# A change to a kernel

A Trainium2 kernel in raw Bass. Each change is traced through the code before it is run; then its result is given, and at the end why.

## The inputs

The reference program's inputs, by name, type and shape:

~~~text
x: float32 [16, 112, 256]
ctx_1024: float32 [16, 375, 256]
L0_xattn_w_q: float32 [256, 256]
L0_xattn_b_q: float32 [256]
L0_xattn_w_kv: float32 [256, 512]
L0_xattn_b_kv: float32 [512]
L0_xattn_w_out: float32 [256, 256]
L0_xattn_b_out: float32 [256]
L0_ffn_gW1: float32 [256, 256]
L0_ffn_gb1: float32 [256]
L0_ffn_gW2: float32 [8, 256]
L0_ffn_gb2: float32 [8]
L0_ffn_eW1: float32 [8, 1024, 256]
L0_ffn_eb1: float32 [8, 1024]
L0_ffn_eW2: float32 [8, 256, 1024]
L0_ffn_eb2: float32 [8, 256]
~~~

## The kernel

This version passes the check below. Parts that the changes do not touch are left out, as marked.

~~~python
from contextlib import ExitStack
import concourse.bass as bass
from concourse import mybir
F32 = mybir.dt.float32
F32R = mybir.dt.float32r
BF16 = mybir.dt.bfloat16
I32 = mybir.dt.int32
ALU = mybir.AluOpType
ACT = mybir.ActivationFunctionType
AX_X = mybir.AxisListType.X
P = 128
B, NQ, C = 16, 112, 256
NKV = 375
KVE = NKV + 1
KVP = 384
CH = KVP // P
CHROWS = [P, P, NKV - 2 * P]
H, D = 16, 16
HH = H // 2
HQ = H // 4
SCALE = float(D) ** -0.5
# ... lines 22 to 27 stand in the diff
PAT = NQ // 16
DFF, E = 1024, 8
IT = C // P
OT = DFF // P
GB = 4
NG = B // GB
# ... lines 34 to 36 left out
QROWS = 6 * D
SROWS = QROWS + 2
class Batch:
    def __init__(self, c, i=None):
        self.c, self.i = c, i
    def __add__(self, n):
        return Batch(self.c + n, self.i)
# ... lines 44 to 49 stand in the diff
    def times(self, per, more=0, of=B):
        if self.i is None:
            return min(per * self.c + more, per * of)
        return self.i * (2 * per) + (per * self.c + more)
    def uses(self, per):
# ... lines 55 to 67 stand in the diff
            step(Batch(s, i))
    for s in range(LOOP_STEP + 2 * LOOPS, LAST_STEP + 1):
        step(Batch(s))
def need(eng, sem, value):
    if isinstance(value, int) and value <= 0:
        return
    eng.wait_ge(sem, value)
def build(nc, x, ctx_t, wq, wk, wv, wo, bo, gw1, small, gb2, w1, eb, w2, out):
    with ExitStack() as stack:
        def psum(name, shape, dt=F32):
            return stack.enter_context(nc.psum_tensor(name, shape, dt))
        def sem(name):
            return stack.enter_context(nc.semaphore(name))
# ... lines 81 to 88 left out
            def take(self, name, shape, dt):
                t = nc.alloc_sbuf_tensor_at(name, shape, dt, offset=self.at)
                self.at += (size(shape, dt) + 31) // 32 * 32
                assert self.at <= self.end, (name, self.at, self.end)
                return t
# ... lines 94 to 102 left out
        w_raw = nc.alloc_sbuf_tensor_at("w_raw", [P, 2, IT, 512], F32, offset=start)
# ... lines 104 to 113 left out
        keep = Region(ffn.at, nc.sbuf_usable_end)
        ident = keep.take("ident", [P, P], F32)
        ident_b = keep.take("ident_b", [P, P], BF16)
        ident_e = keep.take("ident_e", [E, E], F32)
        small_sb = keep.take("small_sb", [P, 8 + 2 * E], F32)
        bq_sb, bk_sb, bv_sb, gb1_sb = (small_sb[:, 2 * n:2 * n + 2] for n in range(4))
        gw2_sb = small_sb[:, 8:8 + 2 * E].rearrange("p (k e) -> p k e", k=2)
# ... lines 121 to 134 stand in the diff
        front = Region(at_w2, at_w1)
        k_f32 = front.take("k_f32", [P, 2, KVE], F32)
        k_rest = front.take("k_rest", [P, 2, KVE], F32)
        k_parts = front.take("k_parts", [P, 3, 2, KVP], BF16)
# ... lines 139 to 144 left out
        x_mid = front.take("x_mid", [NQ, 2, C], F32)
        main = Region(at_main, ffn.at)
        w_f32 = main.take("w_f32", [P, 5, IT, C], F32)
        w_high = main.take("w_high", [P, 5, IT, C], F32R)
        w_low = main.take("w_low", [P, 5, IT, C], F32R)
        x_all = main.take("x_all", [NQ, B, C], F32)
# ... lines 151 to 153 left out
        k_stack = main.take("k_stack", [P, 2, H, KVP], BF16)
        at_ctx = main.at
        c_raw = main.take("c_raw", [P, 2, IT, KVE], F32)
        c_high = main.take("c_high", [P, 2, IT, KVE], F32R)
        c_low = main.take("c_low", [P, 2, IT, KVE], F32R)
        bias_row = main.take("bias_row", [NQ, C], F32)
        bo_row = main.take("bo_row", [NQ, C], F32)
        bv_wide = main.take("bv_wide", [P, 2, NQ], F32)
# ... lines 162 to 167 left out
        pre = Region(at_w1, at_main)
        xq = pre.take("xq", [NQ, 2, GB, C], F32)
        xqt_high = pre.take("xqt_high", [P, 2, IT, GW], F32R)
        xqt_low = pre.take("xqt_low", [P, 2, IT, GW], F32R)
# ... lines 172 to 177 stand in the diff
        q_dram = nc.dram_tensor("q_dram", [B, 3, D, H * NQ], BF16, kind="Internal").ap()
        xmid_dram = nc.dram_tensor("xmid_dram", [T, C], F32, kind="Internal").ap()
# ... lines 180 to 185 left out
        ps_q = banks[:, 4:6, :]
        ps_o = banks[:, 6, :]
        ps_w = banks[:, 7, :]
        x_loaded = [sem(f"x_loaded{g}") for g in range(NG)]
        w_loaded = [sem(f"w_loaded{n}") for n in range(5)]
        small_loaded = sem("small_loaded")
        ones_set, zero_set, ident_set = sem("ones_set"), sem("zero_set"), sem("ident_set")
        minus_set = sem("minus_set")
        stack_set, pad_set = sem("stack_set"), sem("pad_set")
        w_high_done = sem("w_high_done")
        w_low_done = [sem(f"w_low_done{n}") for n in range(5)]
        bv_wide_done, bias_mm, bias_done = sem("bv_wide_done"), sem("bias_mm"), sem("bias_done")
        q_stat, q_aggr, q_norm = sem("q_stat"), sem("q_aggr"), sem("q_norm")
        root_set, eps_added, bits_halved, root_done = sem("root_set"), sem("eps_added"), sem("bits_halved"), sem("root_done")
        q_tr, q_xhigh, q_xlow, q_mm = sem("q_tr"), sem("q_xhigh"), sem("q_xlow"), sem("q_mm")
        q_evac, qr_done, q2_done, q3_done = sem("q_evac"), sem("qr_done"), sem("q2_done"), sem("q3_done")
        q_stored = [sem(f"q_stored{g}") for g in range(NG)]
        c_loaded = [sem("c_loaded0"), sem("c_loaded1")]
        c_high_done, c_low_done = sem("c_high_done"), sem("c_low_done")
        k_mm, v_mm, k_evac, v_evac = sem("k_mm"), sem("v_mm"), sem("k_evac"), sem("v_evac")
        kr_done, k2_done, k3_done = sem("kr_done"), sem("k2_done"), sem("k3_done")
        k_stored = sem("k_stored")
        stack_loaded = [[sem(f"stack_loaded{s}{h}") for h in range(2)] for s in range(2)]
# ... lines 209 to 215 left out
        xb_done, xmid_done, stat_done, aggr_done = (
            sem("xb_done"), sem("xmid_done"), sem("stat_done"), sem("aggr_done"))
# ... lines 218 to 225 left out
        raw_loaded = [sem("raw_loaded0"), sem("raw_loaded1")]
# ... lines 227 to 243 left out
        def _(sp):
            def load_x(g):
                sp.dma_start(x_all[:, GB * g:GB * g + GB, :],
# ... lines 247 to 257 stand in the diff
                need(sp, c_high_done, b.times(1, -1))
# ... lines 259 to 277 stand in the diff
                need(sp, sc_mm, b.times(12, -24 + 6 * (h + 1)))
                cols = slice(h * HH * NQ, (h + 1) * HH * NQ)
                q = q_dram[b.times(1)] if b.i is None else q_dram[bass.ds(b.times(1), 1)].rearrange("a p d t -> (a p) d t")
                for row, part, reps in ((0, 0, 3), (3 * D, 1, 2), (5 * D, 2, 1)):
                    src = q[part:part + 1, :, cols].to_broadcast([reps, D, HH * NQ])
                    sp.dma_start(q_stack[row:row + reps * D, b.slot, cols], src).then_inc(stack_loaded[b.slot][h], 16)
            def load_keys(b, h):
                need(sp, k_stored, b.times(16, 16))
                need(sp, sc_mm, b.times(12, -24 + 6 * (h + 1)))
                k = k_dram[b.slot]
                for row, parts in ((0, 3), (3 * D, 2), (5 * D, 1)):
                    sp.dma_start(
                        k_stack[row:row + parts * D, b.slot, h * HH:(h + 1) * HH, :].rearrange("p h t -> p (h t)"),
                        k[0:parts, :, h * HH * KVP:(h + 1) * HH * KVP].rearrange("p d t -> (p d) t"),
                    ).then_inc(stack_loaded[b.slot][h], 16)
            def load_maxima(b, h):
# ... lines 294 to 299 stand in the diff
                    need(sp, xmid_done, b.times(1, 1))
                    dst = xmid_dram.rearrange("(b q) c -> b q c", q=NQ)
                    dst = dst[b.times(1)] if b.i is None else dst[bass.ds(b.times(1), 1)].rearrange("a q c -> (a q) c")
                    sp.dma_start(dst, x_mid[:, b.slot, :]).then_inc(xmid_stored[b.slot], 16)
                b = s + 1
                if b.exists:
                    load_queries(b, 1)
                    load_keys(b, 1)
                if s.exists:
                    load_maxima(s, 1)
# ... lines 310 to 326 stand in the diff
            sp.dma_start(eb_sb[:, 0:DFF + C], eb).then_inc(eb_loaded, 16)
            sp.dma_start(eb_sb[:, DFF + C:GCOLS], ident_e[:]).then_inc(eb_loaded, 16)
            def load_raw(freed, slot, src):
                sp.wait_ge(wl_done, freed)
                sp.dma_start(w_raw[:, slot], src).then_inc(raw_loaded[slot], 16)
# ... lines 332 to 345 left out
            for s in range(2):
                sp.wait_ge(xmid_stored[s], 16 * B // 2)
# ... lines 348 to 361 left out
        def _(pool):
            pool.memset(c_raw[:, :, :, NKV:KVE], 0.0).then_inc(pad_set, 1)
# ... lines 364 to 370 left out
            pool.memset(magic[:], MAGIC)
            pool.memset(one_half[:], 1.5).then_inc(root_set, 1)
            pool.wait_ge(root_set, 1)
# ... lines 374 to 418 stand in the diff
                        pool.wait_ge(bias_done, 1)
                    need(pool, xmid_done, b.times(1, 0))
# ... lines 421 to 435 stand in the diff
            for s in range(2):
                low_part(s + 1, s, lambda part: w1_parts[:, s, part])
            pool.wait_ge(y_loaded, 16)
            pool.wait_ge(gates_loaded, 16 * PAT)
            for n in range(TT // PAT):
                rows = slice(n * PAT, (n + 1) * PAT)
                pool.tensor_tensor(y[:, rows, :], y[:, rows, :], gates[:, :, 0:C], ALU.add).then_inc(y_ready, 1)
# ... lines 443 to 449 left out
        @block.scalar
        def _(act):
# ... lines 452 to 473 stand in the diff
                for m in range(2):
                    act.wait_ge(q_mm, 2 * g + m + 1)
                    ps = ps_q[:, m, 0:GW].rearrange("p (b t) -> p b t", b=GB)
# ... lines 477 to 488 stand in the diff
                need(act, sc_mm, b.times(12, u + 1))
                need(act, pv_mm, b.times(4, -4 + u // CH + 1))
                act.activation(probs[:, u // CH, u % CH], ps_sc[:, u % 2, 0:HQ * NQ], ACT.Exp,
                               scale=SCALE).then_inc(exp_done, 1)
            def key_evac(b, m):
                if b.exists:
                    need(act, k_mm, b.times(2, m + 1))
                    need(act, kr_done, b.times(1, 0))
                    need(act, k_stored, b.times(16))
                    act.activation(k_f32[:, m, :], ps_w[:, 0:KVE], ACT.Identity, bias=bk_sb[:, m:m + 1])
                    act.activation(k_parts[:, 0, m, 0:KVE], ps_w[:, 0:KVE], ACT.Identity, bias=bk_sb[:, m:m + 1])\
                        .then_inc(k_evac, 1)
            def value_evac(b, c):
                if b.exists:
# ... lines 503 to 505 left out
                    act.activation(v_ones[0:n, b.slot, c, :, 0:D],
                                   ps_w[0:n, 0:C].rearrange("p (h d) -> p h d", h=H), ACT.Copy).then_inc(v_evac, 1)
            def max_copy(b, h):
                if b.exists:
                    need(act, max_tr, b.times(2, h + 1))
                    need(act, max_loaded[h], b.times(16))
                    act.activation(max_rows[:, h, :], ps_max_t, ACT.Copy).then_inc(max_copied, 1)
            def step(s):
                old, last, nxt, new = s + -2, s + -1, s + 1, s + 3
# ... lines 515 to 517 left out
                if last.exists:
                    need(act, pv_mm, last.times(4, 4))
                    need(act, o_tr, last.times(1))
                    act.activation(o_full[:], ps_o[:, 0:4 * NQ], ACT.Copy).then_inc(o_copied, 1)
# ... lines 522 to 529 left out
                exp(s, 3)
                value_evac(nxt, 1)
# ... lines 532 to 541 stand in the diff
                        .then_inc(ot_high_done, 1)
                exp(s, 6)
# ... lines 544 to 546 left out
                key_evac(new, 0)
                exp(s, 9)
                exp(s, 10)
# ... lines 550 to 556 stand in the diff
            for s in range(2):
                high_part(16, s, w1_parts[:, s, 0])
            for g in range(NG):
                for m in range(2):
                    n = 2 * g + m
                    act.wait_ge(g_mm, n + 1)
                    need(act, g_part, n - 1)
                    act.activation(g_relu[:, m, :], banks[:, m, 0:GW], ACT.Relu, bias=gb1_sb[:, m:m + 1])\
                        .then_inc(g_relu_done, 1)
            act.wait_ge(g_gate_mm, 1)
            act.activation(gate_t[:], banks[0:E, 2, 0:NQ], ACT.Identity, bias=gb2_sb[:, 0:1], scale=1.0 / B)\
                .then_inc(g_t_done, 1)
            for n in range(3):
                cols = slice(512 * n, min(512 * (n + 1), GCOLS))
                act.wait_ge(g_exp_mm, n + 1)
                act.activation(g_row[:, cols], banks[0:NQ, 3 + n, 0:cols.stop - cols.start], ACT.Copy)\
# ... lines 573 to 588 left out
            with act.Fori(2, L2P) as ep:
                act.wait_ge(z2_mm, ep * TT - TT)
                for c in range(L2C):
                    high_part(ep * 32 + 16 * (E + c // 2 + 1), c % 2,
# ... lines 593 to 636 stand in the diff
                dve.tensor_copy(q_parts[:, g % 2, 1], q_rest[:]).then_inc(q2_done, 1)
# ... lines 638 to 652 stand in the diff
                    dve.tensor_reduce(maxima[:, b.slot, 2 * k:2 * k + 2], ps_max[k % 2][0:NQ, :, 0:NKV], AX_X, ALU.max)\
                        .then_inc(max_red, 1)
            def max_first(b, h):
                if b.exists:
                    need(dve, max_red, b.times(8, 4 * h + 4))
                    need(dve, max_tr, b.times(2, h - 1))
                    dve.tensor_copy(max_parts[:, h, 0, :], maxima[:, b.slot, HH * h:HH * h + HH]).then_inc(m1_done, 1)
            def max_second(b, h):
                if b.exists:
                    need(dve, m1_done, b.times(2, h + 1))
                    dve.tensor_tensor(max_parts[:, h, 1, :], maxima[:, b.slot, HH * h:HH * h + HH],
                                      max_parts[:, h, 0, :], ALU.subtract).then_inc(m2_done, 1)
            def step(s):
                old, last, nxt, new = s + -2, s + -1, s + 1, s + 2
# ... lines 667 to 673 stand in the diff
                if old.exists:
                    need(dve, xt_high_done, old.times(1, 1))
                    at = old.times(NQ)
                    cols = slice(at, at + NQ) if old.i is None else bass.ds(at, NQ)
                    dve.tensor_tensor(xt_parts[:, 1, :, cols], ps_w[:, 0:2 * NQ].rearrange("p (a t) -> p a t", a=2),
                                      xt_parts[:, 0, :, cols], ALU.subtract).then_inc(xt_low_done, 1)
                reduce_max(nxt, 1)
                if last.exists:
                    need(dve, o_tr, last.times(1, 1))
                    sums = ps_o[0:NQ, :].rearrange("p (h w) -> p h w", w=VW)
                    dve.reciprocal(recip[:], sums[:, :, D]).then_inc(recip_done, 1)
# ... lines 685 to 693 stand in the diff
                max_second(nxt, 0)
                reduce_max(nxt, 4)
                if last.exists:
                    need(dve, ot_high_done, last.times(1, 1))
                    dve.tensor_tensor(ot_low[:], ps_w[:, 0:2 * NQ].rearrange("p (a t) -> p a t", a=2), ot_high[:],
                                      ALU.subtract).then_inc(ot_low_done, 1)
                if last.exists:
                    need(dve, out_mm, last.times(1, 1))
                    need(dve, xb_done, last.times(1, 1))
                    need(dve, xmid_stored[last.slot], last.uses(16) + -16)
                    dve.tensor_tensor(x_mid[:, last.slot, :], ps_w[0:NQ, 0:C], x_bias[:], ALU.add).then_inc(xmid_done, 1)
# ... lines 705 to 720 stand in the diff
                    dve.tensor_reduce(h_sums[:, m, g, :], g_relu[:, m, :].rearrange("p (b t) -> p t b", b=GB),
                                      AX_X, ALU.add).then_inc(g_part, 1)
            dve.wait_ge(g_part, 2 * NG)
            dve.tensor_reduce(h_sum[:], h_sums[:].rearrange("p m g t -> p m t g"), AX_X, ALU.add).then_inc(g_sum, 1)
            dve.wait_ge(gates_loaded, 16 * PAT)
            def add_first(e, s, t):
# ... lines 727 to 729 left out
                dve.scalar_tensor_tensor(out=acc[:, t, 512 * s:512 * s + 512], in0=banks[:, t % NB1, :],
                                         scalar=gate_col, in1=acc[:, t, 512 * s:512 * s + 512],
                                         op0=ALU.mult, op1=ALU.add).then_inc(acc_done, 1)
# ... lines 733 to 741 left out
            def add_second(ep, t):
                dve.wait_ge(z2_mm, ep * TT + (t + 1))
                for k in range(2):
# ... lines 745 to 748 left out
                    dve.scalar_tensor_tensor(out=y[:, t, :], in0=banks[:, t % 2, C * k:C * k + C], scalar=gate_col,
                                             in1=y[:, t, :], op0=ALU.mult, op1=ALU.add).then_inc(y_done, 1)
            def hidden_low(t):
                dve.wait_ge(h_high_done, t + 1)
                ps = banks[:, 4 + 2 * (t % 2):6 + 2 * (t % 2), :].rearrange("p k n -> p (k n)")
                dve.scalar_tensor_tensor(out=h_low[:, t].rearrange("p k n -> p (k n)"), in0=ps, scalar=0.0,
                                         in1=h_high[:, t].rearrange("p k n -> p (k n)"),
                                         op0=ALU.max, op1=ALU.subtract).then_inc(h_low_done, 1)
# ... lines 757 to 766 left out
        def _(pe):
            pe.wait_ge(ident_set, 3)
            xqt, w_part = (xqt_high, xqt_low), (w_high, w_low)
            def query_transpose(g):
                pe.wait_ge(q_norm, GB * (g + 1))
                need(pe, q_xlow, g - 1)
                for j in range(GB):
                    for k in range(IT):
# ... lines 775 to 806 stand in the diff
                    return
                if m == 0:
                    need(pe, c_low_done, b.times(1, 1))
                    need(pe, xmid_done, b.times(1, -3))
                    if b.i is None and b.c < 4:
                        need(pe, v_evac, b.times(3, -3))
                else:
                    need(pe, k_evac, b.times(2, 1))
                three(pe, ps_w[:, 0:KVE], lambda a, k: w_part[a][:, WK, k, P * m:P * m + P],
                      lambda a, k: c_part[a][:, b.slot, k, :], IT).then_inc(k_mm, 1)
# ... lines 817 to 915 left out
            def step(s):
                old, last, nxt, new = s + -2, s + -1, s + 1, s + 3
                scores(s, 0)
                max_transpose(s, 1)
                weigh_values(last, 3)
                max_scores(nxt, 0)
                value_project(nxt, 0)
                scores(s, 1)
                max_scores(nxt, 1)
                token_transpose(old)
                scores(s, 2)
                output_transpose(last)
                scores(s, 3)
                max_scores(nxt, 2)
                value_project(nxt, 1)
                scores(s, 4)
                max_scores(nxt, 3)
                value_project(nxt, 2)
                scores(s, 5)
                weigh_values(s, 0)
                max_scores(nxt, 4)
                output_back(last)
                scores(s, 6)
                max_transpose(nxt, 0)
                weigh_values(s, 1)
                scores(s, 7)
                output_project(last)
                max_scores(nxt, 5)
                scores(s, 8)
                max_scores(nxt, 6)
                key_project(new, 0)
                scores(s, 9)
                weigh_values(s, 2)
                scores(s, 10)
# ... lines 950 to 956 stand in the diff
                    need(pe, g_relu_done, n - 1)
                    if n == 0:
                        pe.wait_ge(xt_low_done, B)
                    three(pe, banks[:, m, 0:GW], lambda a, k: w_part[a][:, GW1, k, P * m:P * m + P],
                          lambda a, k: xt_parts[:, a, k, GW * g:GW * g + GW], IT).then_inc(g_mm, 1)
# ... lines 962 to 972 left out
            def first_layer(e, s, t, first):
# ... lines 974 to 977 left out
                three(pe, banks[:, t % NB1, :], lambda a, k: xt_parts[:, a, k, P * t:P * t + P],
                      lambda a, k: w1_parts[:, s, a, k, :], IT).then_inc(z1_mm, 1)
# ... lines 980 to 1038 left out
        "wq": tiles(a(L0_xattn_w_q)[:, order]), "wk": tiles(w_kv[:, :C][:, order]),
        "wv": tiles(w_kv[:, C:]), "wo": tiles(a(L0_xattn_w_out)), "bo": a(L0_xattn_b_out).reshape(1, C),
        "gw1": tiles(a(L0_ffn_gW1).T), "gb2": a(L0_ffn_gb2).reshape(E, 1),
# ... lines 1042 to 1056 left out
~~~

## The check

Each version is built for the chip and then run in the instruction-level simulator with its race detector on. The run must end, and the outputs must be finite and agree with the reference within bounds. A version can fail by a data race, a semaphore race, a deadlock, NaN or inf, wrong values, a read of memory that it has not written, or a refusal by the build. The simulator fills memory that was never written with NaN and refuses most reads of bytes that still belong to an earlier tile.

## Change 1, to the kernel above

~~~diff
--- before.py
+++ after.py
@@ -22,6 +22,7 @@
 EPS = 1e-5
 MAGIC = 0x5EF759DF
 ROOT_STEPS = 3
+ROOTS = 2
 ROOT_OPS = 1 + 4 * ROOT_STEPS
 T = B * NQ
 TT = T // P
@@ -44,6 +45,8 @@
     @property
     def exists(self):
         return self.i is not None or 0 <= self.c < B
+    def exists_from(self, first):
+        return self.exists and (self.i is not None or self.c >= first)
     @property
     def slot(self):
         return self.c % 2
@@ -55,13 +58,10 @@
         if self.i is None:
             return per * (self.c // 2 + 1)
         return self.i * per + per * (self.c // 2 + 1)
-FIRST_STEP, LOOP_STEP, LOOPS, LAST_STEP = -3, 2, 5, 17
-def steps(eng, step, query_group):
-    for g in range(NG):
-        query_group(g)
-        if g < 2:
-            step(Batch(FIRST_STEP + g))
-    for s in range(FIRST_STEP + 2, LOOP_STEP):
+FIRST_STEP, LOOP_STEP, LOOPS, LAST_STEP = -1, 2, 5, 17
+EARLY = FIRST_STEP + 3
+def steps(eng, step):
+    for s in range(FIRST_STEP, LOOP_STEP):
         step(Batch(s))
     with eng.Fori(0, LOOPS) as i:
         for s in range(LOOP_STEP, LOOP_STEP + 2):
@@ -121,14 +121,14 @@
         gb2_sb = keep.take("gb2_sb", [E, 1], F32)
         gate_t = keep.take("gate_t", [E, NQ], F32)
         max_rows = keep.take("max_rows", [D, 2, NQ], BF16)
-        stats = keep.take("stats", [NQ, GB, 6], F32)
-        mean_var = keep.take("mean_var", [NQ, GB, 2], F32)
-        half_var = keep.take("half_var", [NQ, GB], F32)
-        magic = keep.take("magic", [NQ, GB], I32)
-        one_half = keep.take("one_half", [NQ, GB], F32)
-        half_bits = keep.take("half_bits", [NQ, GB], I32)
-        root_tmp = keep.take("root_tmp", [NQ, GB], F32)
-        rstd = keep.take("rstd", [NQ, GB], F32)
+        stats = keep.take("stats", [NQ, 6], F32)
+        mean_var = keep.take("mean_var", [NQ, B, 2], F32)
+        half_var = keep.take("half_var", [NQ, B], F32)
+        magic = keep.take("magic", [NQ, B], I32)
+        one_half = keep.take("one_half", [NQ, B], F32)
+        half_bits = keep.take("half_bits", [NQ, B], I32)
+        root_tmp = keep.take("root_tmp", [NQ, B], F32)
+        rstd = keep.take("rstd", [NQ, B], F32)
         maxima = keep.take("maxima", [NQ, 2, H], F32)
         max_parts = keep.take("max_parts", [NQ, 2, 2, HH], BF16)
         recip = keep.take("recip", [NQ, H], F32)
@@ -172,6 +172,7 @@
         q_f32 = pre.take("q_f32", [P, 2, GB, 2, NQ], F32)
         q_parts = pre.take("q_parts", [P, 2, 3, GB, 2, NQ], BF16)
         q_rest = pre.take("q_rest", [P, GB, 2, NQ], F32)
+        q_stats = pre.take("q_stats", [NQ, B, 6], F32)
         minus_ones = pre.take("minus_ones", [P, 2 * 2 * H * KVP // P], BF16)
         WQ, WK, WV, WO, GW1 = range(5)
         k_dram = nc.dram_tensor("k_dram", [2, 3, D, H * KVP], BF16, kind="Internal").ap()
@@ -247,11 +248,6 @@
                              x[GB * g:GB * g + GB].rearrange("b q c -> q b c")).then_inc(x_loaded[g], 16)
             def load_w(n, w):
                 sp.dma_start(w_f32[:, n], w).then_inc(w_loaded[n], 16)
-            load_x(0)
-            load_w(WQ, wq)
-            sp.dma_start(small_sb[:], small).then_inc(small_loaded, 16)
-            load_x(1)
-            load_w(WK, wk)
             def load_context(b):
                 if not b.exists:
                     return
@@ -259,19 +255,6 @@
                 need(sp, c_low_done, b.times(1, -1))
                 dram = ctx_t[:, b.times(1), :, :] if b.i is None else ctx_t[:, bass.ds(b.times(1), 1), :, :]
                 sp.dma_start(c_raw[:, b.slot, :, 0:NKV], dram).then_inc(c_loaded[b.slot], 16)
-            sp.wait_ge(pad_set, 1)
-            load_context(Batch(0))
-            load_x(2)
-            load_x(3)
-            load_w(WV, wv)
-            sp.wait_ge(minus_set, 1)
-            sp.dma_start(k_stack[QROWS:SROWS].rearrange("p s h t -> p (s h t)"), minus_ones[:]).then_inc(stack_set, 16)
-            load_w(WO, wo)
-            sp.dma_start(bo_row[:], bo.to_broadcast([NQ, C])).then_inc(small_loaded, 16)
-            sp.dma_start(gb2_sb[:], gb2).then_inc(small_loaded, 16)
-            load_w(GW1, gw1)
-            for n in range(2):
-                sp.dma_start(w_raw[:, n], w1[n]).then_inc(raw_loaded[n], 16)
             def load_queries(b, h):
                 if b.i is None and b.c < NG:
                     sp.wait_ge(q_stored[b.c], 16 * GB)
@@ -294,6 +277,43 @@
                 need(sp, max_copied, b.times(2, h + 1))
                 sp.dma_start(q_stack[QROWS:SROWS, b.slot, h * HH * NQ:(h + 1) * HH * NQ],
                              max_rows[:, h, :]).then_inc(max_loaded[h], 16)
+            def store_keys(b):
+                for h in range(2):
+                    need(sp, stack_loaded[b.slot][h], b.uses(96) + -96)
+                need(sp, k3_done, b.times(1, 1))
+                sp.dma_start(k_dram[b.slot].rearrange("p d (h t) -> (d h) p t", h=HH),
+                             k_parts[:].rearrange("p k m t -> p k (m t)")).then_inc(k_stored, 16)
+            def store_queries(g):
+                sp.wait_ge(q3_done, g + 1)
+                for j in range(GB):
+                    sp.dma_start(q_dram[GB * g + j].rearrange("p d (h t) -> (d h) p t", h=HH),
+                                 q_parts[:, g % 2, :, j].rearrange("p k m t -> p k (m t)")).then_inc(q_stored[g], 16)
+            load_x(0)
+            load_w(WQ, wq)
+            load_x(1)
+            sp.wait_ge(pad_set, 1)
+            load_context(Batch(0))
+            load_w(WK, wk)
+            load_x(2)
+            load_x(3)
+            sp.dma_start(small_sb[:], small).then_inc(small_loaded, 16)
+            load_context(Batch(1))
+            load_w(WV, wv)
+            sp.wait_ge(minus_set, 1)
+            sp.dma_start(k_stack[QROWS:SROWS].rearrange("p s h t -> p (s h t)"), minus_ones[:]).then_inc(stack_set, 16)
+            load_w(WO, wo)
+            sp.dma_start(bo_row[:], bo.to_broadcast([NQ, C])).then_inc(small_loaded, 16)
+            sp.dma_start(gb2_sb[:], gb2).then_inc(small_loaded, 16)
+            load_w(GW1, gw1)
+            load_context(Batch(2))
+            store_queries(0)
+            store_keys(Batch(0))
+            load_queries(Batch(0), 0)
+            load_keys(Batch(0), 0)
+            for g in range(1, NG):
+                store_queries(g)
+            for n in range(2):
+                sp.dma_start(w_raw[:, n], w1[n]).then_inc(raw_loaded[n], 16)
             def step(s):
                 if (s + -2).exists:
                     b = s + -2
@@ -310,17 +330,13 @@
                 load_context(s + 4)
                 b = s + 2
                 if b.exists:
-                    for h in range(2):
-                        need(sp, stack_loaded[b.slot][h], b.uses(96) + -96)
-                    need(sp, k3_done, b.times(1, 1))
-                    sp.dma_start(k_dram[b.slot].rearrange("p d (h t) -> (d h) p t", h=HH),
-                                 k_parts[:].rearrange("p k m t -> p k (m t)")).then_inc(k_stored, 16)
+                    store_keys(b)
                     load_queries(b, 0)
                 if (s + 1).exists:
                     load_maxima(s + 1, 0)
                 if b.exists:
                     load_keys(b, 0)
-            steps(sp, step, lambda g: None)
+            steps(sp, step)
             sp.wait_ge(c_low_done, B)
             sp.wait_ge(v_mm, CH * B)
             sp.wait_ge(ident_set, 3)
@@ -374,45 +390,50 @@
             pool.memset(minus_ones[:], -1.0).then_inc(minus_set, 1)
             pool.memset(k_parts[:, :, :, KVE:KVP], 0.0).then_inc(ones_set, 1)
             pool.memset(v_ones[:, :, :, :, D:VW], 1.0).then_inc(ones_set, 1)
-            def inverse_root(n, before):
-                y, t = rstd[:, 0:n], root_tmp[:, 0:n]
-                pool.tensor_tensor(y.bitcast(I32), magic[:, 0:n], half_bits[:, 0:n], ALU.subtract).then_inc(root_done, 1)
+            def inverse_root(start, end, before):
+                n = slice(start, end)
+                y, t = rstd[:, n], root_tmp[:, n]
+                pool.tensor_tensor(y.bitcast(I32), magic[:, n], half_bits[:, n], ALU.subtract).then_inc(root_done, 1)
                 for k in range(ROOT_STEPS):
                     pool.wait_ge(root_done, before + (4 * k + 1))
                     pool.tensor_tensor(t, y, y, ALU.mult).then_inc(root_done, 1)
                     pool.wait_ge(root_done, before + (4 * k + 2))
-                    pool.tensor_tensor(t, t, half_var[:, 0:n], ALU.mult).then_inc(root_done, 1)
+                    pool.tensor_tensor(t, t, half_var[:, n], ALU.mult).then_inc(root_done, 1)
                     pool.wait_ge(root_done, before + (4 * k + 3))
-                    pool.tensor_tensor(t, one_half[:, 0:n], t, ALU.subtract).then_inc(root_done, 1)
+                    pool.tensor_tensor(t, one_half[:, n], t, ALU.subtract).then_inc(root_done, 1)
                     pool.wait_ge(root_done, before + (4 * k + 4))
                     pool.tensor_tensor(y, y, t, ALU.mult).then_inc(root_done, 1)
-            def query_root(g):
-                pool.wait_ge(bits_halved, g + 1)
-                need(pool, q_norm, GB * g)
-                inverse_root(GB, ROOT_OPS * g)
-            def weight_low(n):
-                pool.wait_ge(w_high_done, n + 1)
-                pool.tensor_tensor(w_low[:, n], w_f32[:, n], w_high[:, n], ALU.subtract).then_inc(w_low_done[n], 1)
-            def query_group(g):
-                if g == 0:
-                    query_root(0)
-                if g + 1 < NG:
-                    query_root(g + 1)
+            def key_rest(b):
+                need(pool, k_evac, b.times(2, 2))
+                pool.tensor_tensor(k_rest[:], k_f32[:], k_parts[:, 0, :, 0:KVE], ALU.subtract).then_inc(kr_done, 1)
+            def key_third(b):
+                need(pool, k2_done, b.times(1, 1))
+                pool.tensor_tensor(k_parts[:, 2, :, 0:KVE], k_rest[:], k_parts[:, 1, :, 0:KVE], ALU.subtract)\
+                    .then_inc(k3_done, 1)
+            def context_low(b):
+                need(pool, c_high_done, b.times(1, 1))
+                pool.tensor_tensor(c_low[:, b.slot], c_raw[:, b.slot], c_high[:, b.slot], ALU.subtract)\
+                    .then_inc(c_low_done, 1)
+            def query_rest(g):
                 pool.wait_ge(q_evac, 2 * (g + 1))
                 need(pool, q3_done, g)
                 pool.tensor_tensor(q_rest[:], q_f32[:, g % 2], q_parts[:, g % 2, 0], ALU.subtract).then_inc(qr_done, 1)
-                if g == 0:
-                    weight_low(WK)
-                    weight_low(WV)
+            pool.wait_ge(bits_halved, 1)
+            inverse_root(0, GB, 0)
+            context_low(Batch(0))
+            pool.wait_ge(bits_halved, 2)
+            inverse_root(GB, B, ROOT_OPS)
+            key_rest(Batch(0))
+            query_rest(0)
+            key_third(Batch(0))
+            context_low(Batch(1))
+            for g in range(1, NG):
+                query_rest(g)
             def step(s):
                 b = s + 2
-                if b.exists:
-                    need(pool, k_evac, b.times(2, 2))
-                    pool.tensor_tensor(k_rest[:], k_f32[:], k_parts[:, 0, :, 0:KVE], ALU.subtract)\
-                        .then_inc(kr_done, 1)
-                    need(pool, k2_done, b.times(1, 1))
-                    pool.tensor_tensor(k_parts[:, 2, :, 0:KVE], k_rest[:], k_parts[:, 1, :, 0:KVE], ALU.subtract)\
-                        .then_inc(k3_done, 1)
+                if b.exists_from(1):
+                    key_rest(b)
+                    key_third(b)
                 b = s + -1
                 if b.exists:
                     if b.i is None and b.c == 0:
@@ -421,15 +442,13 @@
                     src = x_all[:, b.times(1), :] if b.i is None else x_all[:, bass.ds(b.times(1), 1), :]
                     pool.tensor_tensor(x_bias[:], src, bias_row[:], ALU.add).then_inc(xb_done, 1)
                 b = s + 3
-                if b.exists:
-                    need(pool, c_high_done, b.times(1, 1))
-                    pool.tensor_tensor(c_low[:, b.slot], c_raw[:, b.slot], c_high[:, b.slot], ALU.subtract)\
-                        .then_inc(c_low_done, 1)
+                if b.exists_from(EARLY):
+                    context_low(b)
                 b = s + -1
                 if b.exists:
-                    need(pool, bits_halved, b.times(1, 1) + NG)
-                    inverse_root(1, b.times(ROOT_OPS) + ROOT_OPS * NG)
-            steps(pool, step, query_group)
+                    need(pool, bits_halved, b.times(1, 1) + ROOTS)
+                    inverse_root(0, 1, b.times(ROOT_OPS) + ROOT_OPS * ROOTS)
+            steps(pool, step)
             def low_part(r, slot, dst):
                 pool.wait_ge(wh_done, r)
                 pool.tensor_tensor(dst(1), w_raw[:, slot], dst(0), ALU.subtract).then_inc(wl_done, 1)
@@ -452,22 +471,11 @@
             def weight_high(n):
                 act.wait_ge(w_loaded[n], 16)
                 act.activation(w_high[:, n], w_f32[:, n], ACT.Copy).then_inc(w_high_done, 1)
-            def query_store(g):
-                act.wait_ge(q3_done, g + 1)
-                for j in range(GB):
-                    act.dma_start(q_dram[GB * g + j].rearrange("p d (h t) -> (d h) p t", h=HH),
-                                  q_parts[:, g % 2, :, j].rearrange("p k m t -> p k (m t)")).then_inc(q_stored[g], 16)
             def query_high(g):
                 act.wait_ge(q_tr, g + 1)
                 need(act, q_mm, 2 * (g - 1))
                 act.activation(xqt_high[:, g % 2], ps_qt[g % 2][:, :, 0:GW], ACT.Copy).then_inc(q_xhigh, 1)
-            def query_group(g):
-                if g == 0:
-                    weight_high(WQ)
-                    query_high(0)
-                    weight_high(WK)
-                    weight_high(WV)
-                    act.wait_ge(small_loaded, 16)
+            def query_evac(g):
                 need(act, qr_done, g - 1)
                 if g >= 2:
                     act.wait_ge(q_stored[g - 2], 16 * GB)
@@ -477,12 +485,10 @@
                     act.activation(q_f32[:, g % 2, :, m, :], ps, ACT.Identity, bias=bq_sb[:, m:m + 1])
                     act.activation(q_parts[:, g % 2, 0, :, m, :], ps, ACT.Identity, bias=bq_sb[:, m:m + 1])\
                         .then_inc(q_evac, 1)
-                if g + 1 < NG:
-                    query_high(g + 1)
-                query_store(g)
-                if g == NG - 1:
-                    weight_high(WO)
-                    weight_high(GW1)
+            def context_high(b):
+                need(act, c_loaded[b.slot], b.uses(16))
+                need(act, v_mm, b.times(3, -3))
+                act.activation(c_high[:, b.slot], c_raw[:, b.slot], ACT.Copy).then_inc(c_high_done, 1)
             def exp(b, u):
                 if not b.exists:
                     return
@@ -532,10 +538,8 @@
                 exp(s, 4)
                 value_evac(nxt, 2)
                 exp(s, 5)
-                if new.exists:
-                    need(act, c_loaded[new.slot], new.uses(16))
-                    need(act, v_mm, new.times(3, -3))
-                    act.activation(c_high[:, new.slot], c_raw[:, new.slot], ACT.Copy).then_inc(c_high_done, 1)
+                if new.exists_from(EARLY):
+                    context_high(new)
                 if last.exists:
                     need(act, ot_mm, last.times(1, 1))
                     act.activation(ot_high[:], ps_w[:, 0:2 * NQ].rearrange("p (a t) -> p a t", a=2), ACT.Copy)\
@@ -550,7 +554,27 @@
                 exp(s, 11)
                 key_evac(new, 1)
             act.wait_ge(pad_set, 1)
-            steps(act, step, query_group)
+            weight_high(WQ)
+            context_high(Batch(0))
+            weight_high(WK)
+            query_high(0)
+            act.wait_ge(small_loaded, 16)
+            for m in range(2):
+                key_evac(Batch(0), m)
+            weight_high(WV)
+            query_evac(0)
+            query_high(1)
+            context_high(Batch(1))
+            query_high(2)
+            query_evac(1)
+            query_high(3)
+            for m in range(2):
+                key_evac(Batch(1), m)
+            weight_high(WO)
+            weight_high(GW1)
+            query_evac(2)
+            query_evac(3)
+            steps(act, step)
             def high_part(loaded, slot, dst):
                 act.wait_ge(raw_loaded[slot], loaded)
                 act.activation(dst, w_raw[:, slot], ACT.Copy).then_inc(wh_done, 1)
@@ -593,44 +617,37 @@
                               w2_parts[:, bass.ds(ep % 2, 1), c, 0].rearrange("p s a n -> p (s a) n"))
         @block.vector
         def _(dve):
-            def halve_bits(n, aggregated, count):
+            def halve_bits(start, end, aggregated, count):
                 value, of = aggregated
+                n = slice(start, end)
                 dve.wait_ge(of, value)
-                dve.tensor_scalar(half_var[:, 0:n], mean_var[:, 0:n, 1], EPS, 0.5, ALU.add, ALU.mult)\
+                dve.tensor_scalar(half_var[:, n], mean_var[:, n, 1], EPS, 0.5, ALU.add, ALU.mult)\
                     .then_inc(eps_added, 1)
                 dve.wait_ge(eps_added, count)
-                dve.tensor_scalar(half_bits[:, 0:n], half_var[:, 0:n].bitcast(I32), 1, None,
+                dve.tensor_scalar(half_bits[:, n], half_var[:, n].bitcast(I32), 1, None,
                                   ALU.logical_shift_right).then_inc(bits_halved, 1)
-            def query_stats(g):
-                dve.wait_ge(x_loaded[g], 16)
-                need(dve, root_done, ROOT_OPS * g)
-                for j in range(GB):
-                    dve.bn_stats(stats[:, j, :], x_all[:, GB * g + j, :]).then_inc(q_stat, 1)
-                for j in range(GB):
-                    dve.wait_ge(q_stat, GB * g + j + 1)
-                    dve.bn_aggr(mean_var[:, j, :], stats[:, j, :]).then_inc(q_aggr, 1)
-                halve_bits(GB, (GB * (g + 1), q_aggr), g + 1)
+            def query_stats(groups):
+                for g in groups:
+                    dve.wait_ge(x_loaded[g], 16)
+                    for b in range(GB * g, GB * g + GB):
+                        dve.bn_stats(q_stats[:, b, :], x_all[:, b, :]).then_inc(q_stat, 1)
+                for b in range(GB * groups[0], GB * groups[-1] + GB):
+                    dve.wait_ge(q_stat, b + 1)
+                    dve.bn_aggr(mean_var[:, b, :], q_stats[:, b, :]).then_inc(q_aggr, 1)
+                halve_bits(GB * groups[0], GB * groups[-1] + GB, (GB * groups[-1] + GB, q_aggr), 1 + (groups[0] > 0))
             def query_norm(g):
-                dve.wait_ge(root_done, ROOT_OPS * (g + 1))
+                dve.wait_ge(root_done, ROOT_OPS * (1 + (g > 0)))
                 need(dve, q_tr, g - 1)
                 for j in range(GB):
-                    dve.tensor_scalar(xq[:, g % 2, j, :], x_all[:, GB * g + j, :], mean_var[:, j, 0:1],
-                                      rstd[:, j:j + 1], ALU.subtract, ALU.mult).then_inc(q_norm, 1)
-            def query_group(g):
-                if g == 0:
-                    query_stats(0)
-                    dve.wait_ge(w_high_done, WQ + 1)
-                    dve.tensor_tensor(w_low[:, WQ], w_f32[:, WQ], w_high[:, WQ], ALU.subtract)\
-                        .then_inc(w_low_done[WQ], 1)
-                    query_norm(0)
-                if g + 1 < NG:
-                    query_stats(g + 1)
+                    b = GB * g + j
+                    dve.tensor_scalar(xq[:, g % 2, j, :], x_all[:, b, :], mean_var[:, b, 0:1],
+                                      rstd[:, b:b + 1], ALU.subtract, ALU.mult).then_inc(q_norm, 1)
+            def query_low(g):
                 dve.wait_ge(q_xhigh, g + 1)
                 need(dve, q_mm, 2 * (g - 1))
                 dve.tensor_tensor(xqt_low[:, g % 2], ps_qt[g % 2][:, :, 0:GW], xqt_high[:, g % 2], ALU.subtract)\
                     .then_inc(q_xlow, 1)
-                if g + 1 < NG:
-                    query_norm(g + 1)
+            def query_parts(g):
                 dve.wait_ge(qr_done, g + 1)
                 if g >= 2:
                     dve.wait_ge(q_stored[g - 2], 16 * GB)
@@ -638,15 +655,12 @@
                 dve.wait_ge(q2_done, g + 1)
                 dve.tensor_tensor(q_parts[:, g % 2, 2], q_rest[:], q_parts[:, g % 2, 1], ALU.subtract)\
                     .then_inc(q3_done, 1)
-                if g == NG - 1:
-                    dve.wait_ge(small_loaded, 16 * 3)
-                    dve.tensor_copy(bv_wide[:], bv_sb.unsqueeze(2).to_broadcast([P, 2, NQ])).then_inc(bv_wide_done, 1)
-                    for n in (WO, GW1):
-                        dve.wait_ge(w_high_done, n + 1)
-                        dve.tensor_tensor(w_low[:, n], w_f32[:, n], w_high[:, n], ALU.subtract)\
-                            .then_inc(w_low_done[n], 1)
-                    dve.wait_ge(bias_mm, 1)
-                    dve.tensor_tensor(bias_row[:], ps_o[0:NQ, 0:C], bo_row[:], ALU.add).then_inc(bias_done, 1)
+            def weight_low(n):
+                dve.wait_ge(w_high_done, n + 1)
+                dve.tensor_tensor(w_low[:, n], w_f32[:, n], w_high[:, n], ALU.subtract).then_inc(w_low_done[n], 1)
+            def key_second(b):
+                need(dve, kr_done, b.times(1, 1))
+                dve.tensor_copy(k_parts[:, 1, :, 0:KVE], k_rest[:]).then_inc(k2_done, 1)
             def reduce_max(b, k):
                 if b.exists:
                     need(dve, max_mm, b.times(8, k + 1))
@@ -667,7 +681,7 @@
                 max_first(s, 1)
                 max_second(s, 1)
                 if old.exists:
-                    need(dve, root_done, old.times(ROOT_OPS, ROOT_OPS) + ROOT_OPS * NG)
+                    need(dve, root_done, old.times(ROOT_OPS, ROOT_OPS) + ROOT_OPS * ROOTS)
                     dve.tensor_scalar(x_norm[:], x_mid[:, old.slot, :], mean_var[:, 0, 0:1], rstd[:, 0:1],
                                       ALU.subtract, ALU.mult).then_inc(xn_done, 1)
                 reduce_max(nxt, 0)
@@ -685,9 +699,8 @@
                     need(dve, recip_done, last.times(1, 1))
                     dve.tensor_tensor(o_norm[:], sums[:, :, 0:D], recip[:].unsqueeze(2).to_broadcast([NQ, H, D]),
                                       ALU.mult).then_inc(o_normed, 1)
-                if new.exists:
-                    need(dve, kr_done, new.times(1, 1))
-                    dve.tensor_copy(k_parts[:, 1, :, 0:KVE], k_rest[:]).then_inc(k2_done, 1)
+                if new.exists_from(1):
+                    key_second(new)
                 reduce_max(nxt, 2)
                 reduce_max(nxt, 3)
                 max_first(nxt, 0)
@@ -705,16 +718,40 @@
                 if last.exists:
                     need(dve, xmid_done, last.times(1, 1))
                     need(dve, xn_done, last.times(1))
-                    dve.bn_stats(stats[:, 0, :], x_mid[:, last.slot, :]).then_inc(stat_done, 1)
+                    dve.bn_stats(stats[:], x_mid[:, last.slot, :]).then_inc(stat_done, 1)
                     need(dve, stat_done, last.times(1, 1))
                 reduce_max(nxt, 5)
                 if last.exists:
-                    dve.bn_aggr(mean_var[:, 0, :], stats[:, 0, :]).then_inc(aggr_done, 1)
-                    halve_bits(1, (last.times(1, 1), aggr_done), last.times(1, 1) + NG)
+                    dve.bn_aggr(mean_var[:, 0, :], stats[:]).then_inc(aggr_done, 1)
+                    halve_bits(0, 1, (last.times(1, 1), aggr_done), last.times(1, 1) + ROOTS)
                 reduce_max(nxt, 6)
                 reduce_max(nxt, 7)
             dve.wait_ge(ones_set, 1)
-            steps(dve, step, query_group)
+            query_stats([0])
+            weight_low(WQ)
+            query_stats([1, 2, 3])
+            query_norm(0)
+            weight_low(WK)
+            query_low(0)
+            for g in range(1, NG):
+                query_norm(g)
+                if g == 2:
+                    key_second(Batch(0))
+            query_low(1)
+            query_parts(0)
+            query_low(2)
+            weight_low(WV)
+            query_parts(1)
+            query_low(3)
+            dve.wait_ge(small_loaded, 16 * 3)
+            dve.tensor_copy(bv_wide[:], bv_sb.unsqueeze(2).to_broadcast([P, 2, NQ])).then_inc(bv_wide_done, 1)
+            weight_low(WO)
+            weight_low(GW1)
+            query_parts(2)
+            dve.wait_ge(bias_mm, 1)
+            dve.tensor_tensor(bias_row[:], ps_o[0:NQ, 0:C], bo_row[:], ALU.add).then_inc(bias_done, 1)
+            query_parts(3)
+            steps(dve, step)
             for g in range(NG):
                 for m in range(2):
                     dve.wait_ge(g_relu_done, 2 * g + m + 1)
@@ -775,32 +812,12 @@
                         last = pe.transpose(ps_qt[g % 2][:, k, j * NQ:(j + 1) * NQ], xq[:, g % 2, j, P * k:P * k + P],
                                             ident[0:NQ, 0:NQ])
                 last.then_inc(q_tr, 1)
-            def query_group(g):
-                if g == 0:
-                    query_transpose(0)
-                    pe.wait_ge(w_low_done[WQ], 1)
+            def query_project(g):
                 pe.wait_ge(q_xlow, g + 1)
                 for m in range(2):
                     need(pe, q_evac, 2 * g + m - 1)
                     three(pe, ps_q[:, m, 0:GW], lambda a, k: w_part[a][:, WQ, k, P * m:P * m + P],
                           lambda a, k: xqt[a][:, g % 2, k, :], IT).then_inc(q_mm, 1)
-                if g + 1 < NG:
-                    query_transpose(g + 1)
-                if g == 0:
-                    pe.wait_ge(w_low_done[WK], 1)
-                if g == NG - 1:
-                    pe.wait_ge(w_low_done[WV], 1)
-                    pe.wait_ge(bv_wide_done, 1)
-                    for k in range(IT):
-                        last = pe.matmul(ps_o[0:NQ, 0:C], bv_wide[:, k, :], w_f32[:, WO, k, :],
-                                         start=(k == 0), stop=(k == 1))
-                    last.then_inc(bias_mm, 1)
-                    pe.wait_ge(ones_set, 2)
-                    pe.wait_ge(stack_set, 16)
-                    pe.wait_ge(q_evac, 2 * NG)
-                    pe.wait_ge(bias_done, 1)
-                    for n in (WO, GW1):
-                        pe.wait_ge(w_low_done[n], 1)
             c_part = (c_high, c_low)
             def key_project(b, m):
                 if not b.exists:
@@ -950,7 +967,32 @@
                 max_scores(nxt, 7)
                 scores(s, 11)
                 key_project(new, 1)
-            steps(pe, step, query_group)
+            query_transpose(0)
+            pe.wait_ge(w_low_done[WK], 1)
+            for m in range(2):
+                key_project(Batch(0), m)
+            pe.wait_ge(w_low_done[WQ], 1)
+            query_project(0)
+            query_transpose(1)
+            query_transpose(2)
+            query_project(1)
+            query_transpose(3)
+            for m in range(2):
+                key_project(Batch(1), m)
+            query_project(2)
+            pe.wait_ge(w_low_done[WV], 1)
+            pe.wait_ge(bv_wide_done, 1)
+            for k in range(IT):
+                last = pe.matmul(ps_o[0:NQ, 0:C], bv_wide[:, k, :], w_f32[:, WO, k, :], start=(k == 0), stop=(k == 1))
+            last.then_inc(bias_mm, 1)
+            query_project(3)
+            pe.wait_ge(ones_set, 2)
+            pe.wait_ge(stack_set, 16)
+            pe.wait_ge(q_evac, 2 * NG)
+            pe.wait_ge(bias_done, 1)
+            for n in (WO, GW1):
+                pe.wait_ge(w_low_done[n], 1)
+            steps(pe, step)
             for g in range(NG):
                 for m in range(2):
                     n = 2 * g + m
~~~

### Trace

1. Hunks in order.
 - `ROOTS = 2`, `exists_from`, `FIRST_STEP = -1`, `EARLY = 2`; `steps` loses its query-group callback.
 - `stats` shrinks to [NQ, 6]. `mean_var`, `half_var`, `magic`, `one_half`, `half_bits`, `root_tmp` and `rstd` widen from GB to B columns. `q_stats` is added in `pre`.
 - SP: load order changes; `store_keys` and `store_queries` are new, and the latter moves from the ACT queue. The `w_raw` loads move later.
 - Pool: `inverse_root(start, end, before)`; the prologue has key_rest, key_third, context_low and query_rest; weight_low leaves.
 - ACT, DVE and PE: written-out prologues for `ps_qt`, `ps_q`, `ps_w`, `ps_o`, and offsets with ROOTS in place of NG.

2. Batch coverage. The first step is s = -1.
 - ACT: prologue `context_high` 0, 1; the step has new = s+3 = 2 and `exists_from(2)`, so 2 follows.
 - Pool: `context_low` 0, 1, then b = s+3 = 2. `key_rest`/`key_third` 0, then b = s+2 = 1.
 - DVE: `key_second(Batch(0))`, then new = s+2 = 1.
 - PE and ACT: keys 0, 1, then new = 2.
 - SP: contexts 0, 1, 2, then `load_context(s + 4)` = 3; `store_keys` 0, then 1; `load_queries(0,0)` in the prologue, and (0,1) in step -1.
 In a middle trip i is set, so `exists_from` is true; at the tail c ≥ 16 is false. Nothing is skipped or doubled.

3. Root counters. `inverse_root` makes 1 + 4·3 = 13 increments. The first call covers 0:4 and ends at 13; the second has `before` = 13 and ends at 26. The step for batch 0 uses `b.times(ROOT_OPS) + ROOT_OPS * ROOTS` = 26, and DVE waits 13 + 26 = 39. `query_norm` waits 13 for g = 0 and 26 afterwards. `bits_halved` and `eps_added` reach 1 and 2, then `last.times(1, 1) + ROOTS` = 3; batch 15 gives 18. `q_stat` waits run 1..4, then 5..16; `q_aggr` waits are 4 and 16. All agree.

4. Does removing Pool's `need(pool, q_norm, GB * g)` let `rstd` be overwritten early? The two prologue calls write columns 0:4 and 4:16, which are disjoint. The next write, column 0, comes in step 1 behind `bits_halved` ≥ 3; DVE issues that increment after `query_norm(0)`, whose reads precede it on a queue the Trainium skill's PSUM page calls strict FIFO. `half_var` column 0 is rewritten by DVE only after it has waited for `root_done` 26, so Pool's reads are over. `mean_var[:, 0, :]` is rewritten by DVE only behind its wait for `stat_done`, whose `bn_stats` comes after its own reads. `q_stats` is written by `bn_stats` before `bn_aggr`, with `q_stat` between. `magic[:]` and `one_half[:]` memsets cover the widened width.

5. Deadlock over the prologue, run by hand.
 - DVE stats [0], Pool root 0:4, DVE norm 0, PE transpose 0 (`q_tr` 1), ACT `query_high(0)`. Before it ACT needs only w_loaded, pad_set and c_loaded[0].
 - DVE `weight_low(WK)` and Pool `context_low(0)` free `key_project(0, 0)`; ACT `key_evac` gives k_evac 1, then (0,1) gives 2.
 - Pool: root 4:16 needs stats 1..3, which need the x loads and stand behind DVE's `weight_low(WQ)`. `key_rest(0)` follows and sets kr_done 1.
 - DVE norm 1, norm 2 (`q_tr` ≥ 1), `key_second(0)`, norm 3 (`q_tr` ≥ 2). PE reaches transpose 1 after project 0, which needs q_xlow 1 and `w_low_done[WQ]`, both already made.
 - ACT `query_evac(0)`, `query_high(1)`; DVE `query_low(1)`, `query_parts(0)` with qr_done 1 from Pool. PE project 1, transpose 3 (q_xlow ≥ 2).
 - ACT `key_evac(1, 0)` needs `k_stored` ≥ 16. SP gets there after q3_done 1, k3_done 1 and `load_context(2)` with c_high_done ≥ 1, c_low_done ≥ 1. None depends on key 1.
 - ACT `query_evac(2)` needs q_stored[0] 64 and qr_done 1. DVE `query_parts(2)` needs qr_done 3. DVE's `bias_mm` wait comes from PE after project 2 and bv_wide_done, and DVE makes bv_wide before it. `query_evac(3)` needs q_stored[1] 64, which needs q3_done 2. The chain ends.

6. PSUM. Does `key_project(1, 0)` overwrite `ps_w` before `key_evac(0, 1)` has read it? Its v_evac value is 3 - 3 = 0, so that wait vanishes. It waits c_low_done ≥ 2. Pool's `context_low(1)` is behind `key_rest(0)`, which waited k_evac 2. Closed by that queue order. `query_project(g, m)` waits `q_evac` 2g+m-1, the last evacuation of the same bank. Transposes 2 and 3 wait q_xlow 1 and 2; `query_low` itself waits q_xhigh, so both readers of that `ps_qt` slot are finished. Before steps begin PE waits q_evac 8 and bias_done.

7. Shared buffers. `xq[:, 0]` for g = 2 waits q_tr 1. `xqt_high[:, 0]` and low wait q_mm 2. `q_f32[:, 0]` waits qr_done 1; `q_rest` waits q3_done g; `q_parts` slot 0 waits q_stored[0]. `k_rest` for batch 1 waits k_evac 4, which ACT makes after k_stored 16 and so after k3_done 1 of `key_third(0)`, which had k2_done. `k_parts` for batch 1 waits `k_stored` 16 in ACT, and DVE and Pool follow through kr_done. `c_raw` slot 0 for batch 2 waits both c_high_done and c_low_done 1.

8. Bias matmul. PE reads `w_f32[:, WO]` behind `bv_wide_done`, not `w_loaded[WO]`. The Trainium skill's DMA page says two DMAs on one queue are not ordered by completion, so the full small_loaded 48 does not by itself prove the WO bytes landed. Can another chain supply it? DVE's `weight_low(WO)` comes after bv_wide and PE waits for it only later. No chain closes it in hardware terms. The removed code had the identical chain: ACT's WO conversion came after its last store, DVE made bv_wide before waiting w_high_done for WO, and SP issued WO, bo, gb2 in this order. That version passed the detector, so the exposure did not count there; the change adds none. ACT's small_loaded ≥ 16 with later bo and gb2 increments stands likewise on the same queue with the same order.

9. DMA move. `store_queries` on SP waits q3_done and uses the four-DMA count 64 that `load_queries` waits. Moving `w_raw` later keeps its `raw_loaded` counts. DRAM reads of keys wait k_stored.

10. Space. `keep` grows by -64 + 96 + 6·32 = 224 B per partition, `pre` by 384 B; the limits are on left-out lines, so no total can be formed. New operands are plain SBUF slices from partition 0, legal on DVE and Pool; `weight_low` on DVE was already done for WQ and WO.

11. Forecast: the prologue's cycle is free, the counters agree and each reuse has a wait. The riskiest new access is `key_project(Batch(1), 0)` on `ps_w`, closed by `need(pool, k_evac, b.times(2, 2))` ahead of `context_low(Batch(1))`. Remaining doubt lies in the inherited WO read and unseen region limits. A pass is expected.

Verdict before the run: it passes the check (chance of passing: 83 in 100).

### Result

The version failed with a semaphore race.

~~~text
SemaphoreRace: Activation (I-1209) waits for semaphore $109 small_loaded >= 16, which can be met by SP (I-124) (incremented it to 16) and also by SP (I-131) (incremented it to 48): on hardware the wait may pass after either.
~~~

## Trying a fix

Activation's wait `small_loaded` >= 16 means to count the load of `small_sb`, I-124, which brings $109 to 16. The loads of `bo_row` and `gb2_sb` add 32 more; the last, likely I-131, brings it to 48. SP waits for neither I-124 nor Activation between them, so the later increments may meet the wait too. Before the change, `load_w(WK, wk)` followed the small load and ACT converted WK and WV ahead of the wait; now the small load follows WK and x3, and no earlier ACT wait covers it. Step 8 calls the order the same, which it is not. A repair must leave no uncounted increment that can meet the wait. Waiting for all three loads does so without new counts, and leaves WO ahead of `bo_row`. The DVE wait already asks for 48.

~~~diff
--- before.py
+++ after.py
@@ -559,5 +559,5 @@
             weight_high(WK)
             query_high(0)
-            act.wait_ge(small_loaded, 16)
+            act.wait_ge(small_loaded, 16 * 3)
             for m in range(2):
                 key_evac(Batch(0), m)
~~~

At 48 every increment of `small_loaded` is counted, so no other can meet the wait. SP reaches the third load after only `pad_set` and `minus_set`, which Pool gives before it waits for any conversion, so no cycle arises. ACT may wait longer before the first key evacuation, but the new prologue order stays. What remains is a second fault that this one hid, such as the bias matmul's read of WO. Chance of passing: 77 in 100.

The patched version passed the check.

The run confirms that waiting for 48 ends the report and brings no deadlock, though Pool's lines 364-370, on which the forecast leaned, are left out; the patched version was not run on a chip. The full count cures the race but over-orders: `key_evac(Batch(0), m)` now also waits for `bo_row` and `gb2_sb`, which it does not read. Moving the small load ahead of `load_w(WK, wk)` is another place, untested.

## Why change 1 failed

Among DMAs that each add 16 to one semaphore, an increment that a wait did not count is safe only when ordered after the wait or after the increments that the wait counted, unless what the waiting engine has already waited for shows the wait met; this is settled from the tools' source. The passing kernel shared the semaphore too. What differs is what ACT had waited for: in the old code the loads of WK and WV, both issued after the small load, and in the new code no load issued after it. That those waits were what let the old code pass is inferred. It was not that the checker takes all completions of one queue as ordered, for then the later increments would be safe here too.

A chip could be harmed: the Trainium skill's DMA page says that, with two DMAs in flight on one semaphore, a wait can pass before the earlier one has fully landed. ACT could then read `bk_sb` before its bytes have landed. Queue order alone does not give the old protection there: an increment is ordered only behind earlier writes of its own DMA engine.

The trace in hindsight. Step 8 went wrong in its last sentence, which closed the pair as standing "likewise on the same queue with the same order." The diff moves `sp.dma_start(small_sb[:], small)` below `load_w(WK, wk)` and `load_x(3)`, and ACT's new prologue puts the wait before `weight_high(WV)`. Listing what ACT had waited for before that line in each version would have shown the lost cover. A count below the total of three DMAs, where SP waits between them neither for the first one nor for ACT, was enough for suspicion.

Step 8's other exposure, PE reading `w_f32[:, WO]` behind `bv_wide_done`, remains in the patched version: DVE's wait for 48 counts the loads of `small_sb`, `bo_row` and `gb2_sb`, not WO. The simulator's pass does not settle it for a chip. Nor does "No chain closes it in hardware terms": by the DMA page an increment lands after every earlier write from its own DMA engine, and the step did not ask which engines the WO and `bo` DMAs use. The counter and space figures in steps 3 and 10 recount correctly.

To carry over. When a change reorders DMAs or the waits of their consumer, check each wait below a shared semaphore's total: is each uncounted increment ordered after the wait, or after the increments that the wait counts, and what else has the waiting engine already waited for that puts the intended DMA first? On the chip, by the DMA page, another DMA's place on the same queue is not by itself such an order.
